# A change to a kernel

A Trainium2 kernel in raw Bass. Each change is traced through the code before it is run; then its result is given, and at the end why.

## The inputs

From the reference program:

~~~python
kernel_name = 'mk_vit_tower_d2_tok_img512_r4_5cd7cf'
~~~

The reference program's inputs, by name, type and shape:

~~~text
x: float32 [16, 1, 128, 128]
L0_tok_W1_w: float32 [128, 256]
L0_tok_W1_b: float32 [128]
L0_tok_W1_sw: float32 [128, 256]
L0_tok_W1_sb: float32 [128]
L0_tok_W2_w: float32 [128, 256]
L0_tok_W2_b: float32 [128]
L0_tok_W2_sw: float32 [128, 256]
L0_tok_W2_sb: float32 [128]
L0_tok_W3_w: float32 [128, 128]
L0_tok_W3_b: float32 [128]
L0_tok_eps_in1: float32 [256]
L0_tok_eps_out1: float32 [128]
L0_tok_eps_in2: float32 [256]
L0_tok_eps_out2: float32 [128]
L0_attn_qkv: float32 [128, 3, 8, 64]
L0_attn_q_bias: float32 [8, 64]
L0_attn_positional: float32 [64, 8, 64]
L0_attn_out_w: float32 [512, 128]
L0_attn_out_b: float32 [128]
L0_ffn_Wg: float32 [128, 8]
L0_ffn_bg: float32 [8]
L0_ffn_W1: float32 [8, 128, 512]
L0_ffn_b1: float32 [8, 512]
L0_ffn_W2: float32 [8, 512, 128]
L0_ffn_b2: float32 [8, 128]
L1_ffn_Wg: float32 [128, 8]
L1_ffn_W1: float32 [8, 128, 256]
L1_ffn_b1: float32 [8, 256]
L1_ffn_W2: float32 [8, 256, 128]
L1_ffn_b2: float32 [8, 128]
~~~

## The kernel

This version passes the check below. Parts that the changes do not touch are left out, as marked.

~~~python
import numpy as np
import concourse.bass as bass
from concourse import mybir
from contextlib import ExitStack
F32 = mybir.dt.float32
F32R = mybir.dt.float32r
BF16 = mybir.dt.bfloat16
ALU = mybir.AluOpType
ACT = mybir.ActivationFunctionType
AX = mybir.AxisListType
P = 128
B, L, X = 16, 64, 128
TOK = B * L
NT = TOK // P
HALF = TOK // 2
TH = NT // 2
KT = 2
HEADS, HD = 8, 64
NP = HEADS // 2
FREQS = 64
E0, F0 = 8, 512
FT = F0 // P
E1, F1 = 8, 256
CAP = L * 2 // E1
SLOT = 2 * CAP
EPS = 1e-5
MASKED = -1000.0 * HD ** 0.5
NREL = 4
NS = NREL + 2
EO, EI, EOC, BIAS = 0, 256, 260, 262
W3, B3, OB, QB, WO, BG, WG0, WG1 = 0, 128, 256, 384, 388, 900, 908, 916
SMALL = 924
IDENT, PE_, SINS, REV, SLOTS, CONSTS = 0, 128, 256, 320, 328, 360
RAW0 = F0 + FT * X
RAW1 = F1 + 2 * X + 2 + 1
def qkv_bank(n):
    return (0, 1, 2, 3, 5, 6)[n % 6] if n < 12 else (4, 5, 6, 7, 2, 3)[n % 6]
def tower(nc, x_cols, tok_w, tok_eps, qkv_w, pos_w, small, consts, moe0, moe0_b1, moe0_b2, moe1, rel_dram, comb_dram, out):
    names = ["dve_step", "in_tok_w0", "in_tok_w1", "in_eps", "in_x0", "in_x1", "in_small", "in_consts", "in_qkv", "in_pos", "in_moe1",
             "idle_made", "table", "pads_made", "pads_out", "block_zeros", "half_made", "zeros_made",
             "eps_abs", "eps_sqrt", "eps_sign", "eps_root", "noise_outer", "noisy_w", "noisy_b", "pe_bias", "out_bias",
             "gate_full", "inner_full", "gate", "gate_cap", "gate_exp", "gate_log", "gate_sum", "gate_sigmoid",
             "gated_inner", "mixed", "embed_full", "h_ready",
             "ln_stats", "ln_moments", "ln_eps", "ln_rstd", "ln_out",
             "turned", "xt_hi", "xt_lo", "qkv_w_hi", "qkv_w_lo",
             "qkv_full", "q_even", "q_odd", "k_ready", "v_ready", "v_ready_act", "emb_full", "emb_ready",
             "scores_full", "pos_ready", "qk_ready", "rel_added", "row_max", "shifted", "probs", "prob_sum",
             "prob_rsum", "normed", "probs_turned", "probs_t", "heads_full", "heads_t", "mixed_full", "h1_ready",
             "gate_w_hi", "gate_w_lo", "router_full", "router", "combT_full", "combT", "comb_out",
             "w_hi", "w_lo", "p1_full", "silu", "h_hi", "h_lo", "y_full", "y_scaled", "acc", "acc_start",
             "h1_turned", "acc_turned", "h2_ready",
             "x4t", "self_full", "self_max", "self_shift", "self_probs", "self_sum", "self_rsum",
             "self_turned", "self_pt", "self_y", "h3_ready",
             "choice_full", "choice", "choice_turned", "choice_t", "top8", "taken", "top", "slots_turned", "onehot", "gated",
             "gather_full", "xg_hi", "xg_lo", "xn_hi", "xn_lo", "u1_hi", "u1_lo", "e1_full", "gelu", "e1_y_full", "e1_y", "c_turned", "c_ready",
             "y_turned", "y_ready0", "y_ready1", "h4_full", "h4_ready", "out_done"]
    with ExitStack() as ctx:
        S = {n: ctx.enter_context(nc.semaphore(n)) for n in names}
        for n in range(NREL):
            for kind in ("rel_out", "rel_in"):
                S[kind, n] = ctx.enter_context(nc.semaphore(f"{kind}{n}"))
        for n in range(2):
            for kind in ("in_raw", "in_b1", "in_b2", "in_comb"):
                S[kind, n] = ctx.enter_context(nc.semaphore(f"{kind}{n}"))
        def sb(where, name, *shape, dt=F32):
            return where.enter_context(nc.sbuf_tensor(name, [P, *shape], dt))
        banks = ctx.enter_context(nc.psum_tensor("banks", [P, 8, 512], F32))
        bank = [banks[:, n] for n in range(8)]
        cst = sb(ctx, "cst", CONSTS)
        sml = sb(ctx, "sml", SMALL)
        eps = sb(ctx, "eps", BIAS + 4)
        eps_f = sb(ctx, "eps_f", 3, EOC + 2)
        pe_b3 = sb(ctx, "pe_b3", X)
        h_a = sb(ctx, "h_a", NT, X)
        h_b = sb(ctx, "h_b", NT, X)
        xn = sb(ctx, "xn", NT, X)
        xt_hi = sb(ctx, "xt_hi", TOK, dt=F32R)
        xt_lo = sb(ctx, "xt_lo", TOK, dt=F32R)
        stats = sb(ctx, "stats", 4, NT, 6)
        mv = sb(ctx, "mv", 4, NT, 2)
        var_eps = sb(ctx, "var_eps", 4, NT)
        rstd = sb(ctx, "rstd", 4, NT)
        mhalf = sb(ctx, "mhalf", NT)
        raw = [sb(ctx, f"raw{j}", RAW0) for j in range(2)]
        b1 = [sb(ctx, f"b1_{j}", FT) for j in range(2)]
        b2s = [sb(ctx, f"b2s{j}", 1) for j in range(2)]
        w_hi = [sb(ctx, f"w_hi{j}", 2 * F0, dt=F32R) for j in range(2)]
        w_lo = [sb(ctx, f"w_lo{j}", 2 * F0, dt=F32R) for j in range(2)]
        wg_hi = sb(ctx, "wg_hi", E0, dt=F32R)
        wg_lo = sb(ctx, "wg_lo", E0, dt=F32R)
        m1 = sb(ctx, "m1", E1, RAW1)
        idle = sb(ctx, "idle", 512, dt=BF16)
        spare = sb(ctx, "spare", 4)
        s_prob = sb(ctx, "s_prob", NT, P)
        ident = cst[:, IDENT:IDENT + P]
        with ExitStack() as tok:
            x_in = sb(tok, "x_in", 2, KT, HALF)
            tw = sb(tok, "tw", 4, KT, P)
            outer = sb(tok, "outer", 2, KT, P)
            wn = sb(tok, "wn", 2, KT, P)
            bn = sb(tok, "bn", 2)
            gate = sb(tok, "gate", 2, HALF)
            u = sb(tok, "u", 2, HALF)
            softplus = sb(tok, "softplus", 2, HALF)
            inner = sb(tok, "inner", 2, HALF)
            mixed = sb(tok, "mixed", 2, HALF)
        with ExitStack() as att:
            k_emb = sb(att, "k_emb", NP, B + 1, L)
            v_sb = sb(att, "v_sb", NT, HEADS * HD)
# ... lines 110 to 112 left out
            q_block = sb(att, "q_block", NP, B, 2, L)
            qw_hi = sb(att, "qw_hi", 3 * HEADS * HD, dt=F32R)
            qw_lo = sb(att, "qw_lo", 3 * HEADS * HD, dt=F32R)
            qw = sb(att, "qw", 3 * HEADS * HD)
            pw = sb(att, "pw", HEADS * HD)
            pos_sb = sb(att, "pos_sb", NREL, 2, L, NP)
# ... lines 119 to 152 left out
        def read_rel(sp, t):
            n, k = t % NREL, t // NREL
            sp.wait_ge(S["rel_out", n], 16 * (k + 1))
            if k:
                sp.wait_ge(S["rel_added"], t - NREL + 1)
            for n2 in range(2):
                sp.dma_start(rel_sb[n2 * L:(n2 + 1) * L, n].rearrange("p b c n -> p b (c n)"),
                             bass.AP(tensor=rel_dram.tensor, offset=n * P * 1024 + n2 * L * 1024 + (L - 1) * NP,
                                     ap=[[1024 - NP, L], [512, 2], [1, 256]])).then_inc(S["rel_in", n], 16)
        @block.sync
        def _(sp):
# ... lines 164 to 169 left out
            sp.dma_start(pw[0:FREQS], pos_w).then_inc(S["in_pos"], 16)
            sp.dma_start(qw[:], qkv_w).then_inc(S["in_qkv"], 16)
            sp.dma_start(sml[:], small).then_inc(S["in_small"], 16)
            for e in range(2):
# ... lines 174 to 182 left out
            def write_rel(t):
                n, k = t % NREL, t // NREL
                sp.wait_ge(S["pos_ready"], t + 1)
                if k:
                    sp.wait_ge(S["rel_in", n], 32 * k)
                sp.dma_start(bass.AP(tensor=rel_dram.tensor, offset=n * P * 1024, ap=[[1024, P], [512, 2], [1, 256]]),
                             pos_sb[:, n].rearrange("p b c n -> p b (c n)")).then_inc(S["rel_out", n], 16)
# ... lines 190 to 220 left out
                sp.wait_ge(S["h4_ready"], c + 1)
                sp.dma_start(out_v[:, c * TH:(c + 1) * TH], h_a[:, c * TH:(c + 1) * TH]).then_inc(S["out_done"], 16)
            sp.wait_ge(S["out_done"], 32)
        @block.gpsimd
        def _(pool):
            pool.memset(mhalf[:], -0.5).then_inc(S["half_made"], 1)
            def rstd_of(k, c):
                cols = slice(c * TH, (c + 1) * TH)
                n = 2 * k + c
                pool.wait_ge(S["ln_moments"], TH * (n + 1))
                pool.tensor_scalar(var_eps[:, k, cols], mv[:, k, cols, 1], EPS, None, ALU.add).then_inc(S["ln_eps"], 1)
                pool.wait_ge(S["ln_eps"], n + 1)
                pool.tensor_tensor(rstd[:, k, cols], var_eps[:, k, cols], mhalf[:, cols], ALU.pow).then_inc(S["ln_rstd"], 1)
            pool.wait_ge(S["half_made"], 1)
            for n2 in range(2):
                rows = slice(n2 * L, (n2 + 1) * L)
                if n2:
                    pool.wait_ge(S["block_zeros"], 1)
                pool.memset(q_block[rows, :, :, 1 - n2, :].rearrange("p n b i -> p (n b) i"), 0.0).then_inc(S["block_zeros"], 1)
            pool.wait_ge(S["block_zeros"], 2)
            pool.wait_ge(S["in_consts"], 16)
            pool.wait_ge(S["in_small"], 16)
            pool.tensor_tensor(pe_b3[:], cst[:, PE_:PE_ + X], sml[:, B3:B3 + X], ALU.add).then_inc(S["pe_bias"], 1)
            pool.wait_ge(S["qkv_w_hi"], 1)
            pool.tensor_tensor(qw_lo[:], qw[:], qw_hi[:].bitcast(F32), ALU.subtract).then_inc(S["qkv_w_lo"], 1)
            pool.memset(s_prob[:], 0.0).then_inc(S["zeros_made"], 1)
            for c in range(2):
                rstd_of(0, c)
            pool.wait_ge(S["h_ready"], 2)
            for t in range(NT):
                pool.tensor_tensor(h_b[:, t], h_a[:, t], sml[:, OB:OB + X], ALU.add).then_inc(S["out_bias"], 1)
            def low_weights(e, j):
                pool.wait_ge(S["w_hi"], e + 1)
                pool.tensor_tensor(w_lo[j][:], raw[j][:], w_hi[j][:].bitcast(F32), ALU.subtract)\
                    .then_inc(S["w_lo"], 1)
            for e in range(2):
                low_weights(e, e)
            for t in range(NT):
                a = score[:, t % NS].rearrange("p n b j -> p (n b) j")
                if t == 6:
                    rstd_of(1, 0)
                pool.wait_ge(S["prob_rsum"], t + 1)
                pool.tensor_tensor(a, a, srow[:, 2, t].unsqueeze(2).broadcast_to([P, 8, L]), ALU.mult)\
                    .then_inc(S["normed"], 1)
            rstd_of(1, 1)
            def accumulate(e, c):
                pool.wait_ge(S["y_scaled"], 2 + 2 * e + c + 1)
                pool.wait_ge(S["acc"], 2 + 2 * e + c)
                pool.tensor_tensor(acc[:, c], acc[:, c], scaled[:, c], ALU.add).then_inc(S["acc"], 1)
            pool.wait_ge(S["acc_start"], 2)
            pool.nop().then_inc(S["acc"], 2)
            with pool.Fori(0, 3) as i:
                for j in (1, 0):
                    low_weights(2 * i + (3 - j), 1 - j)
                    for c in range(2):
                        accumulate(2 * i + (1 - j), c)
            for c in range(2):
                accumulate(6, c)
            accumulate(7, 0)
            for c in range(2):
                rstd_of(2, c)
            pool.wait_ge(S["u1_hi"], 1)
            pool.tensor_tensor(u1_lo[:], m1[:, :, 0:F1], u1_hi[:].bitcast(F32), ALU.subtract).then_inc(S["u1_lo"], 1)
            for c in range(2):
                rstd_of(3, c)
            for c in range(2):
                tiles = slice(c * TH, (c + 1) * TH)
                pool.wait_ge(S["xn_hi"], c + 1)
                pool.tensor_tensor(xn_lo[:, tiles], xn[:, tiles], xn_hi[:, tiles].bitcast(F32), ALU.subtract)\
                    .then_inc(S["xn_lo"], 1)
            for g in range(4):
                pool.wait_ge(S["onehot"], g + 1)
                pool.tensor_tensor(gated[:, 2 * g:2 * g + 2].rearrange("p t e s -> p (t e) s"),
                                   onehot[:, 2 * g:2 * g + 2].rearrange("p t e s -> p (t e) s").bitcast(F32),
                                   choice[:, 2, 2 * g:2 * g + 2].rearrange("p t e -> p (t e)").unsqueeze(2)
                                   .broadcast_to([P, 2 * E1, SLOT]), ALU.mult).then_inc(S["gated"], 1)
        @block.scalar
        def _(act):
            act.wait_ge(S["eps_abs"], 1)
            act.activation(eps_f[:, 2], eps_f[:, 0], ACT.Sqrt).then_inc(S["eps_sqrt"], 1)
            act.wait_ge(S["in_eps"], 16)
            act.activation(eps_f[:, 1], eps[:, 0:BIAS], ACT.Sign).then_inc(S["eps_sign"], 1)
            for c in range(2):
                act.wait_ge(S["gate_cap"], c + 1)
                act.activation(u[:, c], u[:, c], ACT.Exp).then_inc(S["gate_exp"], 1)
            for c in range(2):
                act.wait_ge(S["gate_exp"], c + 1)
                act.activation(softplus[:, c], u[:, c], ACT.Ln, bias=1.0, scale=0.5).then_inc(S["gate_log"], 1)
            for c in range(2):
                act.wait_ge(S["gate_sum"], c + 1)
                act.activation(u[:, c], softplus[:, c], ACT.Sigmoid).then_inc(S["gate_sigmoid"], 1)
            def turned_hi(n, b, cols):
                act.wait_ge(S["turned"], n + 1)
                act.activation(xt_hi[:, cols], bank[b][:], ACT.Copy).then_inc(S["xt_hi"], 1)
            def copy_qk(c):
                for np_ in range(NP):
                    n = 12 * c + np_
                    act.wait_ge(S["qkv_full"], n + 1)
                    act.activation(q_block[0:L, np_, c * 8:(c + 1) * 8, 0, :],
                                   bank[qkv_bank(n)][0:L].rearrange("p (b i) -> p b i", b=8), ACT.Identity,
                                   bias=sml[0:L, QB + np_:QB + np_ + 1]).then_inc(S["q_even"], 1)
                if c:
                    copy_scores(2)
                for np_ in range(NP):
                    n = 12 * c + NP + np_
                    act.wait_ge(S["qkv_full"], n + 1)
                    act.activation(k_emb[:, np_, c * 8:(c + 1) * 8].rearrange("p b i -> p (b i)"), bank[qkv_bank(n)][:], ACT.Copy)\
                        .then_inc(S["k_ready"], 1)
            def copy_scores(t):
                both = banks[:, 2 * (t % 2):2 * (t % 2) + 2].rearrange("p h (m s j) -> p (h m) s j", m=4, s=2)
                act.wait_ge(S["scores_full"], t + 1)
                if t >= NREL:
                    act.wait_ge(S["rel_out", t % NREL], 16 * (t // NREL))
                act.activation(pos_sb[:, t % NREL].rearrange("p b c n -> p n b c"),
                               both[:, :, 1].rearrange("p (n b) c -> p n b c", n=NP), ACT.Copy).then_inc(S["pos_ready"], 1)
                if t >= NS:
                    act.wait_ge(S["probs_turned"], t - NS + 1)
                act.activation(score[:, t % NS].rearrange("p n b j -> p (n b) j"), both[:, :, 0], ACT.Copy)\
                    .then_inc(S["qk_ready"], 1)
            def exps(t):
                act.wait_ge(S["shifted"], t + 1)
                a = score[:, t % NS].rearrange("p n b j -> p (n b j)")
                act.activation(a, a, ACT.Exp, scale=HD ** -0.5).then_inc(S["probs"], 1)
            for c in range(2):
                act.wait_ge(S["ln_stats"], (c + 1) * TH)
                act.activation(h_a[:, c * TH:(c + 1) * TH].rearrange("p t x -> p (t x)"), bank[5 + c][:], ACT.Copy)\
                    .then_inc(S["h_ready"], 1)
            turned_hi(0, 7, slice(0, HALF))
            copy_qk(0)
            act.wait_ge(S["in_small"], 16)
            act.activation(wg_hi[:], sml[:, WG0:WG0 + E0], ACT.Copy).then_inc(S["gate_w_hi"], 1)
            for e in range(2):
                act.wait_ge(S["in_raw", e], 16)
                act.activation(w_hi[e][:], raw[e][:], ACT.Copy).then_inc(S["w_hi"], 1)
            turned_hi(1, 4, slice(HALF, TOK))
            for t in range(2):
                copy_scores(t)
            copy_qk(1)
            exps(0)
            copy_scores(3)
            for t in range(2):
                act.wait_ge(S["qkv_full"], 12 + 2 * NP + t + 1)
                act.activation(v_sb[:, TH + t], bank[qkv_bank(12 + 2 * NP + t)][:], ACT.Copy).then_inc(S["v_ready_act"], 1)
            for t in range(NT + 1):
                if t >= 1:
                    act.wait_ge(S["probs_turned"], t)
                    if t >= 3:
                        act.wait_ge(S["heads_full"], t - 2)
                    act.activation(probs_t[:, (t - 1) % 2].rearrange("p n j -> p (n j)"), bank[4][:], ACT.Copy)\
                        .then_inc(S["probs_t"], 1)
                if t == NT - 1:
                    act.activation(spare[:, 2:3], mhalf[:, 0:1], ACT.Silu).then_inc(S["table"], 1)
                if t + 1 < NT:
                    exps(t + 1)
                if t + NREL < NT:
                    copy_scores(t + NREL)
                if t == NT:
                    turned_hi(2, 2, slice(0, HALF))
                if t >= 1:
                    act.wait_ge(S["heads_full"], t)
                    if t >= 3:
                        act.wait_ge(S["mixed_full"], t - 2)
                    for b2 in range(2):
                        act.activation(heads_t[:, (t - 1) % 2, :, b2 * L:(b2 + 1) * L],
                                       bank[5 + b2][:, 0:NP * L].rearrange("p (n i) -> p n i", n=NP), ACT.Copy)\
                            .then_inc(S["heads_t"], 1)
            def silus(e, c, j, first=False):
                if c == 0:
                    act.wait_ge(S["in_b1", j], 8 * (e - j) + 16)
                for ft in range(FT):
                    n = 8 * e + 4 * c + ft
                    act.wait_ge(S["p1_full"], n + 1)
                    if not first:
                        act.wait_ge(S["h_lo"], n - 3)
                    act.activation(hid[:, ft], bank[ft][:], ACT.Silu, bias=b1[j][:, ft:ft + 1]).then_inc(S["silu"], 1)
            def high_weights(e, j):
                act.wait_ge(S["in_raw", j], 8 * (e - j) + 16)
                act.wait_ge(S["y_full"], 2 * e)
                act.activation(w_hi[j][:], raw[j][:], ACT.Copy).then_inc(S["w_hi"], 1)
            act.wait_ge(S["mixed_full"], NT)
            silus(0, 0, 0, first=True)
            turned_hi(3, 7, slice(HALF, TOK))
            for c in range(2):
                act.wait_ge(S["h1_turned"], c + 1)
                act.activation(acc[:, c], bank[5 + c][:], ACT.Copy).then_inc(S["acc_start"], 1)
            silus(0, 1, 0)
            act.wait_ge(S["router"], 1)
            act.activation(rt[:, 9, 0:NT], rt[:, 8, 0:NT], ACT.Tanh, scale=0.5).then_inc(S["router"], 1)
            act.wait_ge(S["combT_full"], 1)
            act.activation(comb_t[0:NT * E0], bank[5][0:NT * E0, 0:P], ACT.Copy).then_inc(S["combT"], 1)
            silus(1, 0, 1)
            with act.Fori(0, 3) as i:
                for j in (1, 0):
                    high_weights(2 * i + (3 - j), 1 - j)
                    silus(2 * i + (2 - j), 1, j)
                    silus(2 * i + (3 - j), 0, 1 - j)
            silus(7, 1, 1)
            act.wait_ge(S["half_made"], 1)
            act.activation(spare[:, 0:1], mhalf[:, 0:1], ACT.Exp).then_inc(S["table"], 1)
            act.wait_ge(S["in_moe1"], 16)
            act.activation(u1_hi[:], m1[:, :, 0:F1], ACT.Copy).then_inc(S["u1_hi"], 1)
            def copy_turned(n, b, c):
                act.wait_ge(S["turned"], n + 1)
                act.activation(x4t[:, c * TH:(c + 1) * TH].rearrange("p t j -> p (t j)"), bank[b][:], ACT.Copy)\
                    .then_inc(S["x4t"], 1)
            for c in range(2):
                act.wait_ge(S["ln_stats"], 2 * NT + (c + 1) * TH)
                act.activation(h_a[:, c * TH:(c + 1) * TH].rearrange("p t x -> p (t x)"), bank[4 + c][:], ACT.Copy)\
                    .then_inc(S["h2_ready"], 1)
            for c in range(2):
                copy_turned(4 + c, 6 + c, c)
            act.wait_ge(S["zeros_made"], 1)
            for c in range(2):
                tiles = slice(c * TH, (c + 1) * TH)
                act.wait_ge(S["self_shift"], c + 1)
                for b2 in range(2):
                    rows = slice(b2 * L, (b2 + 1) * L)
                    act.activation(s_prob[rows, tiles, b2 * L:(b2 + 1) * L], s_shift[rows, tiles], ACT.Exp)\
                        .then_inc(S["self_probs"], 1)
            for c in range(2):
                act.wait_ge(S["self_turned"], c + 1)
                act.activation(s_pt[:, c * TH:(c + 1) * TH].rearrange("p t j -> p (t j)"), bank[2 + c][:], ACT.Copy)\
                    .then_inc(S["self_pt"], 1)
            for c in range(2):
                copy_turned(6 + c, c, c)
            def high_tokens(c):
                tiles = slice(c * TH, (c + 1) * TH)
                act.wait_ge(S["ln_out"], 3 * NT + (c + 1) * TH)
                act.activation(xn_hi[:, tiles], xn[:, tiles], ACT.Copy).then_inc(S["xn_hi"], 1)
            high_tokens(0)
            act.wait_ge(S["choice"], 1)
            act.activation(choice[:, 1], choice[:, 0], ACT.Exp).then_inc(S["choice"], 1)
            high_tokens(1)
            act.wait_ge(S["choice_turned"], 1)
            act.activation(st[0:NT * E1, 0], bank[3][0:NT * E1, 0:P], ACT.Copy).then_inc(S["choice_t"], 1)
            act.activation(spare[:, 1:2], mhalf[:, 0:1], ACT.Gelu).then_inc(S["table"], 1)
            for g in range(4):
                act.wait_ge(S["gather_full"], g + 1)
                act.activation(xg_hi[:, :, 2 * g:2 * g + 2].rearrange("p e t s -> p t e s"),
                               bank[4 + g][:].rearrange("p (t e s) -> p t e s", t=2, e=E1), ACT.Copy)\
                    .then_inc(S["xg_hi"], 1)
            def copy_y(eg):
                act.wait_ge(S["y_turned"], 2 * eg + 1)
                act.activation(y_nat[:, 0:TH, eg], bank[6][:].rearrange("p (t x) -> p t x", t=TH), ACT.Copy)\
                    .then_inc(S["y_ready0"], 1)
            for e in range(E1):
                act.wait_ge(S["e1_full"], e + 1)
                if e >= 2:
                    act.wait_ge(S["e1_y_full"], e - 1)
                for ft in range(2):
                    act.activation(hmid[:, e % 2, ft], bank[e % 2][:, ft * NT * SLOT:(ft + 1) * NT * SLOT], ACT.Gelu,
                                   bias=m1[:, e, RAW1 - 3 + ft:RAW1 - 2 + ft]).then_inc(S["gelu"], 1)
                if e == 5:
                    copy_y(0)
            copy_y(1)
        @block.tensor
        def _(pe):
            mm = pe.matmul
            def three(out_, l_hi, l_lo, r_hi, r_lo, start=True, stop=True):
                mm(out_, l_hi, r_hi, start=start, stop=False)
                mm(out_, l_hi, r_lo, start=False, stop=False)
                return mm(out_, l_lo, r_hi, start=False, stop=stop)
            def turn(k, c, b, src):
                for t in range(TH):
                    pe.wait_ge(S["ln_out"], (2 * k + c) * TH + t + 1)
                    last = pe.transpose(bank[b][:, t * P:(t + 1) * P], src[:, c * TH + t], ident)
                last.then_inc(S["turned"], 1)
            def keep_busy(n, b):
                for _ in range(n):
                    mm(bank[b][:], idle[:, 0:P], idle[:], start=True, stop=True)
            pe.wait_ge(S["idle_made"], 1)
            keep_busy(10, 7)
            for layer, full in ((0, "gate_full"), (1, "inner_full")):
                pe.wait_ge(S["noisy_w"], layer + 1)
                for c in range(2):
                    pe.wait_ge(S["in_x0"] if c == 0 else S["in_x1"], 16)
                    for kt in range(KT):
                        last = mm(bank[2 * c + layer][:], wn[:, layer, kt], x_in[:, c, kt], start=kt == 0, stop=kt == KT - 1)
                    last.then_inc(S[full], 1)
            pe.wait_ge(S["in_pos"], 16)
# ... lines 501 to 517 left out
            def project(c):
# ... lines 519 to 521 left out
                for m in range(12):
                    n = 12 * c + m
                    qkv_bank_free(n)
                    if m < 8:
                        w = slice(m * P, (m + 1) * P)
                        last = three(bank[qkv_bank(n)][:], qw_hi[:, w], qw_lo[:, w], xt_hi[:, cols], xt_lo[:, cols])
                    else:
                        x_ = slice(c * HALF + (m - 8) * P, c * HALF + (m - 7) * P)
                        w = slice(8 * P, 12 * P)
                        last = three(bank[qkv_bank(n)][:], xt_hi[:, x_], xt_lo[:, x_], qw_hi[:, w], qw_lo[:, w])
                    last.then_inc(S["qkv_full"], 1)
                    if c and m in (3, 7):
# ... lines 534 to 552 left out
            def wait_item(n):
                c, m = n // 12, n % 12
                if m < 4:
                    pe.wait_ge(S["q_even"], 4 * c + m + 1)
                    pe.wait_ge(S["q_odd"], 4 * c + m + 1)
                elif m < 8:
                    pe.wait_ge(S["k_ready"], 4 * c + m - 3)
                elif c and m < 10:
                    pe.wait_ge(S["v_ready_act"], m - 7)
                else:
                    pe.wait_ge(S["v_ready"], 4 * c + m - 7 - 2 * c)
# ... lines 564 to 653 left out
            def down(e, c, j, first=False):
                if first:
                    pe.wait_ge(S["acc_start"], 2)
                pe.wait_ge(S["y_scaled"], 2 * e + c + 1)
                for ft in range(FT):
                    pe.wait_ge(S["h_lo"], 8 * e + 4 * c + ft + 1)
                    w = slice(F0 + ft * X, F0 + (ft + 1) * X)
                    last = three(bank[6 + c][:], w_hi[j][:, w], w_lo[j][:, w], hid_hi[:, c, ft], hid_lo[:, c, ft],
                                 start=ft == 0, stop=ft == FT - 1)
                last.then_inc(S["y_full"], 1)
            pe.nop().then_inc(S["y_full"], 2)
            up(0, 0, 0, first=True, parts=(1, 2, 3))
            def turn_h1(c):
                pe.wait_ge(S["h1_ready"], (c + 1) * TH)
                pe.wait_ge(S["heads_t"], 2 * NT)
                for t in range(TH):
                    last = pe.transpose(bank[5 + c][:, t * P:(t + 1) * P], h_b[:, c * TH + t], ident)
                last.then_inc(S["h1_turned"], 1)
# ... lines 672 to 701 left out
            def tile_of(src, t):
                return src[:, t // TH, t % TH * P:(t % TH + 1) * P]
# ... lines 704 to 715 left out
            def self_scores(c):
                pe.wait_ge(S["x4t"], c + 1)
                for t in range(c * TH, (c + 1) * TH):
                    for b2 in range(2):
                        img = slice((2 * t + b2) * L, (2 * t + b2 + 1) * L)
                        o = t % TH * L
                        last = mm(bank[c][b2 * L:(b2 + 1) * L, o:o + L], x4f[:, img], x4f[:, img], start=True, stop=True)
                last.then_inc(S["self_full"], 1)
# ... lines 724 to 742 left out
            def choose(c):
                pe.wait_ge(S["x4t"], 2 + c + 1)
                for t in range(c * TH, (c + 1) * TH):
                    last = mm(bank[2][:, t * E1:(t + 1) * E1], x4t[:, t], sml[:, WG1:WG1 + E1], start=True, stop=True)
                return last
# ... lines 748 to 768 left out
            def turn_gates(g):
                pe.wait_ge(S["gated"], g + 1)
                pe.wait_ge(S["onehot"], 4)
                if g >= 2:
                    pe.wait_ge(S["c_ready"], g - 1)
                for k in range(4):
                    t, eg = 2 * g + k // 2, k % 2
                    last = pe.transpose(bank[2 + g % 2][:, k * P:(k + 1) * P],
                                        gated[:, t, eg * 4:(eg + 1) * 4].rearrange("p e s -> p (e s)"), ident)
                last.then_inc(S["c_turned"], 1)
            def up1(e):
                if e >= 2:
                    pe.wait_ge(S["gelu"], 2 * e - 2)
                for ft in range(2):
                    w = slice(ft * P, (ft + 1) * P)
                    last = three(bank[e % 2][:, ft * NT * SLOT:(ft + 1) * NT * SLOT], u1_hi[:, e, w], u1_lo[:, e, w],
                                 xg_hi[:, e].rearrange("p t s -> p (t s)"), xg_lo[:, e].rearrange("p t s -> p (t s)"))
                last.then_inc(S["e1_full"], 1)
            def down1(e):
                pe.wait_ge(S["gelu"], 2 * e + 2)
                if e >= 2:
                    pe.wait_ge(S["e1_y"], e - 1)
                for ft in range(2):
                    last = mm(bank[4 + e % 2][:, 0:NT * SLOT], m1[:, e, F1 + ft * X:F1 + (ft + 1) * X],
                              hmid[:, e % 2, ft], start=ft == 0, stop=ft == 1)
                last.then_inc(S["e1_y_full"], 1)
            def turn_y(eg):
                pe.wait_ge(S["e1_y"], 4 * (eg + 1))
                for c in range(2):
                    if eg:
                        pe.wait_ge(S["y_ready0"] if c == 0 else S["y_ready1"], 1)
                    for t in range(TH):
                        last = pe.transpose(bank[6 + c][:, t * P:(t + 1) * P],
                                            y_g[:, c * TH + t, eg * 4:(eg + 1) * 4].rearrange("p e s -> p (e s)"), ident)
                    last.then_inc(S["y_turned"], 1)
            def combine(eg, c):
                pe.wait_ge(S["y_ready0"] if c == 0 else S["y_ready1"], eg + 1)
                pe.wait_ge(S["c_ready"], 4)
                for t in range(TH):
                    tt = c * TH + t
                    last = mm(bank[2 + c][:, t * P:(t + 1) * P], c_mat[:, tt, eg], y_nat[:, tt, eg],
                              start=eg == 0 and t == 0, stop=eg == 1 and t == TH - 1)
                return last
            turn_gates(0)
            turn_gates(1)
            pe.wait_ge(S["u1_lo"], 1)
            pe.wait_ge(S["xg_lo"], 4)
            up1(0)
            for e in range(E1):
                if e + 1 < E1:
                    up1(e + 1)
                if e < 2:
                    turn_gates(2 + e)
                down1(e)
                if e == 4:
                    turn_y(0)
                if e in (5, 6):
                    combine(0, e - 5)
            keep_busy(2, 0)
            turn_y(1)
            for c in range(2):
                combine(1, c).then_inc(S["h4_full"], 1)
        @block.vector
        def _(dve):
            steps = [0]
            def link(ins):
                steps[0] += 1
                ins.then_inc(S["dve_step"], 1)
                dve.wait_ge(S["dve_step"], steps[0])
            dve.memset(idle[:], 0.0).then_inc(S["idle_made"], 1)
            dve.memset(pads[:], MASKED).then_inc(S["pads_made"], 1)
            dve.wait_ge(S["in_eps"], 16)
            dve.scalar_tensor_tensor(out=eps_f[:, 0], in0=eps[:, 0:BIAS], scalar=-1.0, in1=eps[:, 0:BIAS], op0=ALU.mult, op1=ALU.max)\
               .then_inc(S["eps_abs"], 1)
            dve.wait_ge(S["eps_sign"], 1)
            dve.wait_ge(S["eps_sqrt"], 1)
            dve.tensor_tensor(eps_f[:, 0], eps_f[:, 1], eps_f[:, 2], ALU.mult).then_inc(S["eps_root"], 1)
            dve.wait_ge(S["eps_root"], 1)
            for layer in range(2):
                dve.wait_ge(S["in_tok_w0"] if layer == 0 else S["in_tok_w1"], 16)
                for kt in range(KT):
                    ei = EI + 2 * layer + kt
                    dve.scalar_tensor_tensor(out=outer[:, layer, kt], in0=tw[:, 2 * layer + 1, kt],
                                             scalar=eps_f[:, 0, ei:ei + 1], in1=eps_f[:, 0, layer * P:(layer + 1) * P],
                                             op0=ALU.mult, op1=ALU.mult).then_inc(S["noise_outer"], 1)
                b = BIAS + 2 * layer
                dve.scalar_tensor_tensor(out=bn[:, layer:layer + 1], in0=eps[:, b + 1:b + 2],
                                         scalar=eps_f[:, 0, EOC + layer:EOC + layer + 1], in1=eps[:, b:b + 1],
                                         op0=ALU.mult, op1=ALU.add).then_inc(S["noisy_b"], 1)
                dve.wait_ge(S["noise_outer"], 2 * layer + 2)
                dve.tensor_tensor(wn[:, layer], tw[:, 2 * layer], outer[:, layer], ALU.add).then_inc(S["noisy_w"], 1)
            for c in range(2):
                dve.wait_ge(S["noisy_b"], 1)
                dve.wait_ge(S["gate_full"], c + 1)
                dve.tensor_scalar(gate[:, c], bank[2 * c][:], bn[:, 0:1], None, ALU.add).then_inc(S["gate"], 1)
                dve.wait_ge(S["gate"], c + 1)
                dve.tensor_scalar(u[:, c], gate[:, c], 40.0, None, ALU.min).then_inc(S["gate_cap"], 1)
            dve.wait_ge(S["noisy_b"], 2)
            for c in range(2):
                dve.wait_ge(S["inner_full"], c + 1)
                dve.scalar_tensor_tensor(out=inner[:, c], in0=bank[2 * c + 1][:], scalar=bn[:, 1:2], in1=gate[:, c],
                                         op0=ALU.add, op1=ALU.mult).then_inc(S["gated_inner"], 1)
            dve.wait_ge(S["in_qkv"], 16)
            dve.tensor_copy(qw_hi[:], qw[:]).then_inc(S["qkv_w_hi"], 1)
            for c in range(2):
                dve.wait_ge(S["gate_log"], c + 1)
                dve.tensor_tensor(softplus[:, c], softplus[:, c], gate[:, c], ALU.add).then_inc(S["gate_sum"], 1)
            dve.wait_ge(S["noisy_w"], 2)
            dve.wait_ge(S["gate_sum"], 2)
            dve.wait_ge(S["emb_full"], 1)
            dve.tensor_copy(k_emb[:, :, B], bank[4][:, 0:NP * L].rearrange("p (n v) -> p n v", n=NP)).then_inc(S["emb_ready"], 1)
            for c in range(2):
                dve.wait_ge(S["gate_sigmoid"], c + 1)
                dve.wait_ge(S["gated_inner"], c + 1)
                dve.tensor_tensor(mixed[:, c], inner[:, c], u[:, c], ALU.mult).then_inc(S["mixed"], 1)
            def norm_stats(k, src, t):
                dve.bn_stats(stats[:, k, t], src[:, t]).then_inc(S["ln_stats"], 1)
            def norm_moment(k, t):
                dve.wait_ge(S["ln_stats"], k * NT + t + 1)
                dve.bn_aggr(mv[:, k, t], stats[:, k, t]).then_inc(S["ln_moments"], 1)
            def norm_moments(k, c):
                for t in range(c * TH, (c + 1) * TH):
                    norm_moment(k, t)
            def norm_apply(k, c, src):
                dve.wait_ge(S["ln_rstd"], 2 * k + c + 1)
                for t in range(c * TH, (c + 1) * TH):
                    dve.tensor_scalar(xn[:, t], src[:, t], mv[:, k, t, 0:1], rstd[:, k, t:t + 1], ALU.subtract, ALU.mult)\
                        .then_inc(S["ln_out"], 1)
            def turned_lo(n, b, cols):
                dve.wait_ge(S["xt_hi"], n + 1)
                dve.tensor_tensor(xt_lo[:, cols], bank[b][:], xt_hi[:, cols].bitcast(F32), ALU.subtract)\
                    .then_inc(S["xt_lo"], 1)
            for c in range(2):
                dve.wait_ge(S["embed_full"], c + 1)
                for t in range(TH):
                    dve.bn_stats(stats[:, 0, c * TH + t], bank[5 + c][:, t * X:(t + 1) * X]).then_inc(S["ln_stats"], 1)
                norm_moments(0, c)
            for c in range(2):
                dve.wait_ge(S["h_ready"], c + 1)
                norm_apply(0, c, h_a)
            def probs_of(t):
                return score[:, t % NS].rearrange("p n b j -> p (n b) j")
            def add_rel(t):
                dve.wait_ge(S["qk_ready"], t + 1)
                dve.wait_ge(S["rel_in", t % NREL], 32 * (t // NREL + 1))
                dve.tensor_tensor(score[:, t % NS], score[:, t % NS], rel_sb[:, t % NREL].rearrange("p b j n -> p n b j"),
                                  ALU.add).then_inc(S["rel_added"], 1)
            def row_max(t):
                dve.wait_ge(S["rel_added"], t + 1)
                dve.reduce_max(srow[:, 0, t], probs_of(t), AX.X).then_inc(S["row_max"], 1)
            def shift(t):
                dve.wait_ge(S["row_max"], t + 1)
                dve.tensor_tensor(probs_of(t), probs_of(t), srow[:, 0, t].unsqueeze(2).broadcast_to([P, 8, L]), ALU.subtract)\
                    .then_inc(S["shifted"], 1)
            def row_sum(t):
                dve.wait_ge(S["probs"], t + 1)
                dve.reduce_sum(srow[:, 1, t], probs_of(t), AX.X).then_inc(S["prob_sum"], 1)
            def row_recip(t):
                dve.wait_ge(S["prob_sum"], t + 1)
                dve.reciprocal(srow[:, 2, t], srow[:, 1, t]).then_inc(S["prob_rsum"], 1)
            def q_odd(c):
                for np_ in range(NP):
                    n = 12 * c + np_
                    dve.wait_ge(S["qkv_full"], n + 1)
                    dve.tensor_scalar(q_block[L:P, np_, c * 8:(c + 1) * 8, 1, :],
                                      bank[qkv_bank(n)][L:P].rearrange("p (b i) -> p b i", b=8),
                                      sml[L:P, QB + np_:QB + np_ + 1], None, ALU.add).then_inc(S["q_odd"], 1)
            def copy_v(c):
                for t in range(2 * c, TH):
                    n = 12 * c + 2 * NP + t
                    dve.wait_ge(S["qkv_full"], n + 1)
                    dve.tensor_copy(v_sb[:, c * TH + t], bank[qkv_bank(n)][:]).then_inc(S["v_ready"], 1)
            turned_lo(0, 7, slice(0, HALF))
            q_odd(0)
            copy_v(0)
            turned_lo(1, 4, slice(HALF, TOK))
            q_odd(1)
            for t in range(2):
                add_rel(t)
                row_max(t)
                shift(t)
            row_sum(0)
            row_recip(0)
            copy_v(1)
            dve.wait_ge(S["gate_w_hi"], 1)
            dve.tensor_tensor(wg_lo[:], sml[:, WG0:WG0 + E0], wg_hi[:].bitcast(F32), ALU.subtract).then_inc(S["gate_w_lo"], 1)
# ... lines 955 to 977 left out
            def splits(e, c, steps=range(FT + 1)):
                dve.wait_ge(S["y_full"], 2 * e + c + 1)
                for ft in steps:
                    n = 8 * e + 4 * c + ft
                    if ft < FT:
                        dve.wait_ge(S["silu"], n + 1)
                        dve.tensor_copy(hid_hi[:, c, ft], hid[:, ft]).then_inc(S["h_hi"], 1)
                    if ft:
                        dve.wait_ge(S["h_hi"], n)
                        dve.tensor_tensor(hid_lo[:, c, ft - 1], hid[:, ft - 1], hid_hi[:, c, ft - 1].bitcast(F32),
                                          ALU.subtract).then_inc(S["h_lo"], 1)
# ... lines 989 to 994 left out
            def bc(v):
                return v.unsqueeze(2).broadcast_to([P, NT, E0])
# ... lines 997 to 1016 left out
            def scale(e, c, j):
                dve.wait_ge(S["y_full"], 2 + 2 * e + c + 1)
                if c == 0:
                    dve.wait_ge(S["in_comb", j], 8 * (e - j) + 16)
                    dve.wait_ge(S["in_b2", j], 8 * (e - j) + 16)
                dve.wait_ge(S["acc"], 2 * e + c + 1)
                dve.scalar_tensor_tensor(out=scaled[:, c], in0=bank[6 + c][:], scalar=b2s[j][:],
                                         in1=comb_bc[j][:, c * HALF:(c + 1) * HALF], op0=ALU.add, op1=ALU.mult)\
                    .then_inc(S["y_scaled"], 1)
# ... lines 1026 to 1047 left out
            def self_front(c):
                tiles = slice(c * TH, (c + 1) * TH)
                sc = bank[c][:, 0:TH * L].rearrange("p (t j) -> p t j", t=TH)
                dve.wait_ge(S["self_full"], c + 1)
                link(dve.reduce_max(s_row[:, 0, tiles], sc, AX.X))
                dve.tensor_tensor(s_shift[:, tiles], sc, s_row[:, 0, tiles].unsqueeze(2).broadcast_to([P, TH, L]), ALU.subtract)\
                    .then_inc(S["self_shift"], 1)
            def self_sum(c):
                tiles = slice(c * TH, (c + 1) * TH)
                dve.wait_ge(S["self_probs"], 2 * c + 2)
                link(dve.reduce_sum(s_row[:, 1, tiles], s_prob[:, tiles], AX.X))
                dve.reciprocal(s_row[:, 2, tiles], s_row[:, 1, tiles]).then_inc(S["self_rsum"], 1)
# ... lines 1060 to 1085 left out
            R = slice(0, NT * E1)
# ... lines 1087 to 1099 left out
            dve.wait_ge(S["taken"], 4)
            link(dve.tensor_scalar(st[R, 3], st[R, 0], 0.0, None, ALU.is_lt))
            link(dve.tensor_tensor_scan(st[R, 4], st[R, 1], st[R, 3], 0.0, ALU.mult, ALU.add))
            dve.tensor_tensor(st[R, 5], st[R, 4], st[R, 3], ALU.mult).then_inc(S["top"], 1)
# ... lines 1104 to 1112 left out
            def low_gathered(g):
                dve.wait_ge(S["xg_hi"], g + 1)
                dve.tensor_tensor(xg_lo[:, :, 2 * g:2 * g + 2].rearrange("p e t s -> p t e s"),
                                  bank[4 + g][:].rearrange("p (t e s) -> p t e s", t=2, e=E1),
                                  xg_hi[:, :, 2 * g:2 * g + 2].rearrange("p e t s -> p t e s").bitcast(F32), ALU.subtract)\
                    .then_inc(S["xg_lo"], 1)
            def copy_gates(g):
                dve.wait_ge(S["c_turned"], g + 1)
                dve.tensor_copy(c_mat[:, 2 * g:2 * g + 2].rearrange("p t g x -> p (t g x)"), bank[2 + g % 2][:])\
                    .then_inc(S["c_ready"], 1)
            def copy_y(eg):
                dve.wait_ge(S["y_turned"], 2 * eg + 2)
                dve.tensor_copy(y_nat[:, TH:NT, eg], bank[7][:].rearrange("p (t x) -> p t x", t=TH)).then_inc(S["y_ready1"], 1)
# ... lines 1126 to 1129 left out
            for e in range(E1):
                dve.wait_ge(S["e1_y_full"], e + 1)
                dve.tensor_scalar(y_g[:, :, e], bank[4 + e % 2][:, 0:NT * SLOT].rearrange("p (t s) -> p t s", t=NT),
                                  m1[:, e, RAW1 - 1:RAW1], None, ALU.add).then_inc(S["e1_y"], 1)
                if e == 4:
                    copy_y(0)
# ... lines 1136 to 1141 left out
def shape_tables():
    c = np.zeros((P, CONSTS), np.float32)
    c[:, IDENT:IDENT + P] = np.eye(P, dtype=np.float32)
    at = np.arange(L, dtype=np.float32)[:, None]
    div = np.exp(np.arange(0, X, 2, dtype=np.float32) * np.float32(-np.log(10000.0) / X)).astype(np.float32)
    angle = (at * div).astype(np.float32)
    enc = np.stack([np.sin(angle), np.cos(angle)], axis=-1).reshape(L, X)
    c[:, PE_:PE_ + X] = np.concatenate([enc, enc])
    index = np.arange(FREQS)
    frequency = np.pi * (2 / 2500) ** (index // 2 / (FREQS // 2 - 1))
    sins = np.sin(frequency * np.arange(L)[:, None] + np.pi / 2 * (index % 2))
    c[0:FREQS, SINS:SINS + L] = sins.astype(np.float32)[::-1].T
    c[:, REV:REV + E0] = E0 - np.arange(E0)
    c[:, SLOTS:SLOTS + SLOT] = 1 + np.arange(SLOT)
    return c
def kernel(**inputs):
    import concourse.bacc as bacc
    from concourse.bass_utils import run_bass_kernel_spmd
    a = {k: np.asarray(v) for k, v in inputs.items()}
    def rows(v):
        return np.broadcast_to(v[None, :], (P, v.shape[0]))
    def parts(w):
        return w.reshape(-1, P, w.shape[-1]).transpose(1, 0, 2).reshape(P, -1)
    x = a["x"].reshape(B, L // 8, 16, 8, 16).transpose(2, 4, 0, 1, 3)
    x = x.reshape(KT, P, 2, HALF).transpose(1, 2, 0, 3)
    tok = {k[7:]: v for k, v in a.items() if k.startswith("L0_tok_")}
    tok_w = np.stack([parts(tok[k].T) for k in ("W1_w", "W1_sw", "W2_w", "W2_sw")], 1).reshape(P, 4, KT, P)
    tok_eps = np.concatenate(
        [rows(tok["eps_out1"]), rows(tok["eps_out2"]), tok["eps_in1"].reshape(KT, P).T, tok["eps_in2"].reshape(KT, P).T]
        + [tok[k][:, None] for k in ("eps_out1", "eps_out2", "W1_b", "W1_sb", "W2_b", "W2_sb")], 1)
    small = np.concatenate(
        [tok["W3_w"].T, rows(tok["W3_b"]), rows(a["L0_attn_out_b"]), a["L0_attn_q_bias"].reshape(NP, P).T,
         parts(a["L0_attn_out_w"]), rows(a["L0_ffn_bg"]), a["L0_ffn_Wg"], a["L1_ffn_Wg"]], 1)
    moe = []
    for layer in ("L0_ffn_", "L1_ffn_"):
        w1, b1, w2, b2 = (a[layer + k] for k in ("W1", "b1", "W2", "b2"))
        moe.append(np.stack([np.concatenate([w1[e], parts(w2[e]), b1[e].reshape(-1, P).T, b2[e][:, None]], 1)
                             for e in range(w1.shape[0])]))
    arrays = {
# ... lines 1181 to 1186 left out
    for name, v in arrays.items():
        arrays[name] = np.ascontiguousarray(v)
        args.append(nc.dram_tensor(name, v.shape, F32, kind="ExternalInput").ap())
    args.append(nc.dram_tensor("rel_dram", (NREL, P, 1024), F32, kind="Internal").ap())
    args.append(nc.dram_tensor("comb_dram", (NT * E0, P), F32, kind="Internal").ap())
    out = nc.dram_tensor("out", (B, L, X), F32, kind="ExternalOutput").ap()
# ... lines 1193 to 1196 left out
~~~

## The check

Each version is built for the chip and then run in the instruction-level simulator with its race detector on. The run must end, and the outputs must be finite and agree with the reference within bounds. A version can fail by a data race, a semaphore race, a deadlock, NaN or inf, wrong values, a read of memory that it has not written, or a refusal by the build. The simulator fills memory that was never written with NaN and refuses most reads of bytes that still belong to an earlier tile. The race detector takes semaphore waits and drains, with what follows from them, as order. Queue order serves between TensorE's matmuls and transposes, except in the row-tile case below; on another engine it does not order a compute instruction's write after an earlier compute instruction's read, whatever the distance. It also counts as data races, when nothing orders them, two engines on one PSUM bank and 32-partition quadrant, reads included; two matmuls from different row tiles of one tiling mode into one bank and quadrant; and two Pool instructions in which different Q7 cores both read or both write the same 16 partitions, the cores being counted from each operand's start partition. A wait on an engine's compute instruction covers its earlier compute instructions. Most reads of SBUF or PSUM bytes last written under another tensor's name are refused, padding included.

## Change 1, to the kernel above

~~~diff
--- before.py
+++ after.py
@@ -24,6 +24,7 @@
 CAP = L * 2 // E1
 SLOT = 2 * CAP
 EPS = 1e-5
+E_CAP = float(np.exp(40.0))
 MASKED = -1000.0 * HD ** 0.5
 NREL = 4
 NS = NREL + 2
@@ -300,15 +301,20 @@
             act.activation(eps_f[:, 2], eps_f[:, 0], ACT.Sqrt).then_inc(S["eps_sqrt"], 1)
             act.wait_ge(S["in_eps"], 16)
             act.activation(eps_f[:, 1], eps[:, 0:BIAS], ACT.Sign).then_inc(S["eps_sign"], 1)
+            act.wait_ge(S["half_made"], 1)
+            act.activation(spare[:, 3:4], mhalf[:, 0:1], ACT.Exp).then_inc(S["table"], 1)
+            act.wait_ge(S["noisy_b"], 1)
+            for c in range(2):
+                act.wait_ge(S["gate_full"], c + 1)
+                act.activation(u[:, c], bank[2 * c][:], ACT.Exp, bias=bn[:, 0:1]).then_inc(S["gate_exp"], 1)
             for c in range(2):
                 act.wait_ge(S["gate_cap"], c + 1)
-                act.activation(u[:, c], u[:, c], ACT.Exp).then_inc(S["gate_exp"], 1)
-            for c in range(2):
-                act.wait_ge(S["gate_exp"], c + 1)
                 act.activation(softplus[:, c], u[:, c], ACT.Ln, bias=1.0, scale=0.5).then_inc(S["gate_log"], 1)
             for c in range(2):
                 act.wait_ge(S["gate_sum"], c + 1)
                 act.activation(u[:, c], softplus[:, c], ACT.Sigmoid).then_inc(S["gate_sigmoid"], 1)
+            act.wait_ge(S["in_qkv"], 16)
+            act.activation(qw_hi[:], qw[:], ACT.Copy).then_inc(S["qkv_w_hi"], 1)
             def turned_hi(n, b, cols):
                 act.wait_ge(S["turned"], n + 1)
                 act.activation(xt_hi[:, cols], bank[b][:], ACT.Copy).then_inc(S["xt_hi"], 1)
@@ -415,7 +421,6 @@
                     silus(2 * i + (2 - j), 1, j)
                     silus(2 * i + (3 - j), 0, 1 - j)
             silus(7, 1, 1)
-            act.wait_ge(S["half_made"], 1)
             act.activation(spare[:, 0:1], mhalf[:, 0:1], ACT.Exp).then_inc(S["table"], 1)
             act.wait_ge(S["in_moe1"], 16)
             act.activation(u1_hi[:], m1[:, :, 0:F1], ACT.Copy).then_inc(S["u1_hi"], 1)
@@ -858,18 +863,17 @@
                 dve.wait_ge(S["noise_outer"], 2 * layer + 2)
                 dve.tensor_tensor(wn[:, layer], tw[:, 2 * layer], outer[:, layer], ALU.add).then_inc(S["noisy_w"], 1)
             for c in range(2):
+                dve.wait_ge(S["gate_exp"], c + 1)
+                dve.tensor_scalar(u[:, c], u[:, c], E_CAP, None, ALU.min).then_inc(S["gate_cap"], 1)
                 dve.wait_ge(S["noisy_b"], 1)
                 dve.wait_ge(S["gate_full"], c + 1)
                 dve.tensor_scalar(gate[:, c], bank[2 * c][:], bn[:, 0:1], None, ALU.add).then_inc(S["gate"], 1)
+            dve.wait_ge(S["noisy_b"], 2)
+            for c in range(2):
                 dve.wait_ge(S["gate"], c + 1)
-                dve.tensor_scalar(u[:, c], gate[:, c], 40.0, None, ALU.min).then_inc(S["gate_cap"], 1)
-            dve.wait_ge(S["noisy_b"], 2)
-            for c in range(2):
                 dve.wait_ge(S["inner_full"], c + 1)
                 dve.scalar_tensor_tensor(out=inner[:, c], in0=bank[2 * c + 1][:], scalar=bn[:, 1:2], in1=gate[:, c],
                                          op0=ALU.add, op1=ALU.mult).then_inc(S["gated_inner"], 1)
-            dve.wait_ge(S["in_qkv"], 16)
-            dve.tensor_copy(qw_hi[:], qw[:]).then_inc(S["qkv_w_hi"], 1)
             for c in range(2):
                 dve.wait_ge(S["gate_log"], c + 1)
                 dve.tensor_tensor(softplus[:, c], softplus[:, c], gate[:, c], ALU.add).then_inc(S["gate_sum"], 1)
~~~

### Trace

1. Hunks, in order.
 - `E_CAP = float(np.exp(40.0))`: a new host constant, about 2.35e17.
 - Scalar block, start: a dummy Exp into `spare[:, 3:4]`, incrementing `table`. Exp now reads `bank[2 * c]` (banks 0 and 2) with bias `bn[:, 0:1]`, writes `u[:, c]` and increments `gate_exp`. Ln follows `gate_cap`. The `qw_hi` copy moves here, after the Sigmoids.
 - Scalar block, late: `act.wait_ge(S["half_made"], 1)` is removed.
 - Vector block: the cap now acts on `u` after `gate_exp`, followed by the `gate` add from PSUM. The `gate` wait moves to the `inner` loop, and the `qw_hi` copy with its `in_qkv` wait goes.

2. `E_CAP`. `np` is imported at the top, so the name exists. It is used as an fp32 immediate of `ALU.min`, and 2.35e17 fits fp32. This closes at once.

3. Dummy Exp. Is `mhalf` written first, and is column 3 inside `spare`? `pool.memset(mhalf[:], -0.5).then_inc(S["half_made"], 1)` is Pool's first instruction and waits for nothing. ACT waits for 1. `spare = sb(ctx, "spare", 4)` has columns 0 to 3, and the other printed writes use 2:3, 0:1 and 1:2. The bytes are disjoint. The `table` count rises by one, and no printed line waits on it. The late wait removed in the third hunk is covered by this earlier one on the same engine, and `mhalf` is never rewritten in the printed lines.

4. Exp from PSUM: operands. ScalarE may read PSUM, and the Trainium skill's ScalarE page gives `func(scale * in + bias)` with a per-partition [P,1] bias. Who writes the bias? DVE layer 0 writes `bn[:, 0:1]` with `noisy_b` 1, and layer 1 writes `bn[:, 1:2]` with `noisy_b` 2. ACT waits for 1. Both increments come from DVE in program order, and the first is column 0. The layer 1 write touches the neighbouring column only. No overlap.

5. Exp from PSUM: banks. PE issues layer 0, c=0 to bank 0 (`gate_full` 1), then c=1 to bank 2 (`gate_full` 2), then layer 1 to banks 1 and 3.
 - c=0: ACT reads bank 0 after `gate_full` 1, while PE may write bank 2. Different banks.
 - DVE's first read of bank 0 is the `gate` add, after `dve.wait_ge(S["gate_exp"], c + 1)` with c=0. ACT has finished bank 0 by then.
 - c=1: ACT reads bank 2 while DVE may read bank 0. DVE turns to bank 2 only after `gate_exp` 2.
 - `inner` reads banks 1 and 3, which ACT never reads here.
 So no two engines share a bank and quadrant unordered among these accesses.

6. Who rewrites banks 0 to 3 afterwards? Project's bodies and lines 501 to 517 are partly left out. Formerly `gate_cap` followed the `gate` read. Now `gate_cap` c+1 precedes it, so a PE wait on `gate_cap` would be too weak. No printed PE line waits on it. What is printed: `mixed` depends on `gated_inner`, which follows both PSUM reads on DVE, and the ACT reads precede `gate_exp`. The `embed_full` matmul consumes `mixed`, so everything from the layer norm onward stands behind every one of these reads. Project consumes `xt_hi`, which comes from that norm. Ordered.

7. The chain on `u`, c=0: Exp writes, `gate_exp` 1. DVE waits for 1, caps in place, `gate_cap` 1. ACT waits for 1, Ln reads `u`, writes `softplus`, `gate_log` 1. DVE adds `gate`, `gate_sum` 1. ACT waits for 1, Sigmoid overwrites `u`. Its write after Ln's read is ordered through `gate_log` and `gate_sum`. For c=1 the values are all 2, same sequence. `gate_exp` gets exactly two increments from ACT and `gate_cap` two from DVE, so no wait can be met by the wrong one.

8. Is the value kept? Formerly exp(min(g, 40)). Now min(exp(g), exp(40)). Exp is monotone, so these agree apart from table error. If g exceeded about 88, Exp could give inf in `u` before the cap. The bias is added in fp32 as DVE did, by one fused multiply-add with scale 1. Whether a drawn g reaches 88 cannot be read from the inputs. A gate from a 256-wide product reaching that size is unlikely, and only `u` would hold it.

9. `gate` on DVE. c=0 writes `gate[:, 0]`, `gate` 1; c=1 gives 2. The `inner` loop now has `dve.wait_ge(S["gate"], c + 1)` before reading `gate[:, c]`. The later `softplus` add comes after both waits. `bn[:, 0:1]` is guarded by the retained `noisy_b` 1 and `bn[:, 1:2]` by `noisy_b` 2. DVE's read-after-write needs are met by semaphores, as the skill's VectorE page demands.

10. `qw_hi` moved to ACT. `qw` is landed by DMA with `in_qkv` 16, and ACT waits for 16. The Copy into F32R is the form `w_hi` already takes. Pool waits on `qkv_w_hi` 1 before `qw_lo`, so both the high part and ACT's read are complete. Could `qw_hi` lie over live `tok` bytes? `q_block` precedes it in `att`, and Pool memsets `q_block` with no wait on the token stage. `qw` itself is loaded by an early DMA. The token scope totals 36,872 bytes plus padding. `k_emb` (17,408) and `v_sb` (16,384) give 33,792, then lines 110 to 112 and `q_block` (4·16·2·64·4 = 32,768) come before `qw_hi`, already 66,560. It starts past the token bytes.

11. The removed DVE copy also carried order: `qkv_w_hi` used to cover DVE's gate and inner work. Who leaned on it? Pool's next instructions touch `qw_lo`, `s_prob` and `rstd`. `s_prob` and `rstd` are in `ctx`, and `qw_lo` lies beyond `qw_hi`. PE is covered by `mixed` as in step 6. The `k_emb[:, :, B]` write, whose last 256-byte slice starts at 3·4352+4096 = 17,152 and falls on `gate`, still stands behind `gate_sum` 2, which covers every reader of `gate` and, through `gate_log` and `gate_exp`, ACT's work on `u`.

12. Could the engines lock? ACT: `half_made` (Pool, free), `noisy_b` 1 (DVE, after `eps_sqrt` and `eps_sign`, which ACT issued earlier), `gate_full` (PE, after `noisy_w` 1). DVE reaches its `gate_exp` wait after both `noisy_w` increments, so PE is not starved of layer 1. `gate_log` needs only `gate_cap`; `gate_sum` needs `gate_log`. ACT's `in_qkv` is an SP load. Pool's longer wait on `qkv_w_hi` blocks `rstd_of(0)`, needed only after `embed_full`; no ACT instruction before the copy needs it. `mixed` needs `gate_sigmoid`, which precedes the copy. No cycle.

13. Weighing. No fault was found. The riskiest new access is ACT's read of banks 0 and 2, which DVE also reads. It is closed by `dve.wait_ge(S["gate_exp"], c + 1)` ahead of the `gate` add. The remaining doubt is the left-out PE lines and a hypothetical wait there on `gate_cap`. The forecast is a pass.

Verdict before the run: it passes the check (chance of passing: 90 in 100).

### Result

The version passed the check.

## Why change 1 passed

A near version failed with a data race:

~~~text
PsumBankConflict: PSUM bank conflict (core 0): Activation READ(banks) and the earlier DVE READ(banks) both use PSUM bank 0, partitions 0-31, and nothing orders them: the earlier instruction is DVE instruction #13 and engine Activation is only synchronized with DVE instructions through #8.
[cut]
~~~

From that version to this one:

~~~diff
--- before.py
+++ after.py
@@ -864,9 +864,9 @@
                 dve.tensor_tensor(wn[:, layer], tw[:, 2 * layer], outer[:, layer], ALU.add).then_inc(S["noisy_w"], 1)
             for c in range(2):
+                dve.wait_ge(S["gate_exp"], c + 1)
+                dve.tensor_scalar(u[:, c], u[:, c], E_CAP, None, ALU.min).then_inc(S["gate_cap"], 1)
                 dve.wait_ge(S["noisy_b"], 1)
                 dve.wait_ge(S["gate_full"], c + 1)
                 dve.tensor_scalar(gate[:, c], bank[2 * c][:], bn[:, 0:1], None, ALU.add).then_inc(S["gate"], 1)
-                dve.wait_ge(S["gate_exp"], c + 1)
-                dve.tensor_scalar(u[:, c], u[:, c], E_CAP, None, ALU.min).then_inc(S["gate_cap"], 1)
             dve.wait_ge(S["noisy_b"], 2)
             for c in range(2):
~~~

The riskiest point is that the change gives banks 0 and 2 a second reader. ACT now runs Exp on `bank[2 * c][:]`, and DVE still adds the bias from the same bank; before the change only DVE read them here. The rule, from the message and from the Trainium skill's PSUM page alike, is that two engines may not use one bank and quadrant unordered, reads included.

The order comes from `dve.wait_ge(S["gate_exp"], c + 1)`. It stands ahead of the `gate` add and is incremented by the Exp itself. For c=0 DVE touches bank 0 only after value 1; for c=1 it touches bank 2 only after value 2.

The near version put that wait, with the cap, after the add. Both engines then started on bank 0 once `gate_full` reached 1. Counting DVE's printed instructions from 1, #13 is the c=0 `gate` add. ACT was synchronized through #8, the layer 0 `wn` add, likely because PE's `gate_full` follows `noisy_w` 1. That matches the message.

The skill page reports that ScalarE reads beside VectorE reads of one bank and quadrant raise the collision error on trn2. The near version on a chip: not run.

The trace in hindsight. Step 5 decided it: DVE's first read of bank 0 stands behind `gate_exp` 1 and that of bank 2 behind `gate_exp` 2. "ACT's work on `u`" in step 11 holds for the Exp and the Ln alone: the Sigmoid on `u` waits for `gate_sum` and is not covered by it, and nothing turns on that, since the slice falls on `gate`. The sums of step 10 recount to 36,872, 33,792 and 66,560 bytes, and the 17,152 of step 11 holds.

Step 6 rested partly on left-out PE lines, among them the `embed_full` matmul. Steps 10 and 11 assumed that buffers are laid out in the order of the code. Step 8 left the size of the drawn gates open. The pass settles these for the simulator: no left-out wait made the new `gate_cap` order too weak, and no non-finite value failed the check on these inputs.

To carry over. When a change gives a PSUM bank and quadrant a second reading engine, check that one engine's wait that covers the other's completed read stands before its own read of that bank and quadrant, not merely before its use of the other's result.
